# A change to a kernel

A Trainium2 kernel in raw Bass. Each change is traced through the code before it is run; then its result is given, and at the end why.

## The inputs

The reference program's inputs, by name, type and shape:

~~~text
x: float32 [3125, 256]
src: int32 [50000]
dst: int32 [50000]
edge_attr_64: float32 [50000, 64]
L0_gnn_W1: float32 [256, 256]
L0_gnn_b1: float32 [256]
L0_gnn_W2: float32 [256, 256]
L0_gnn_b2: float32 [256]
L0_gnn_W3: float32 [256, 256]
L0_gnn_b3: float32 [256]
L1_gnn_Wv: float32 [256, 256]
L1_gnn_bv: float32 [256]
L1_gnn_wq: float32 [256]
L1_gnn_bq: float32 []
L1_gnn_wk: float32 [256]
L1_gnn_bk: float32 []
L2_gnn_eps: float32 []
L2_gnn_ee_w1: float32 [64, 256]
L2_gnn_ee_b1: float32 [256]
L2_gnn_ee_w2: float32 [256, 256]
L2_gnn_ee_b2: float32 [256]
L2_gnn_w1: float32 [256, 1024]
L2_gnn_b1: float32 [1024]
L2_gnn_g1: float32 [1024]
L2_gnn_be1: float32 [1024]
L2_gnn_w2: float32 [1024, 1024]
L2_gnn_b2: float32 [1024]
L2_gnn_g2: float32 [1024]
L2_gnn_be2: float32 [1024]
L2_gnn_w3: float32 [1024, 256]
L2_gnn_b3: float32 [256]
L2_gnn_bn_g: float32 [256]
L2_gnn_bn_b: float32 [256]
L3_gnn_W1: float32 [256, 256]
L3_gnn_a1_src: float32 [256]
L3_gnn_a1_dst: float32 [256]
L3_gnn_b1: float32 [256]
L3_gnn_W2: float32 [256, 256]
L3_gnn_a2_src: float32 [256]
L3_gnn_a2_dst: float32 [256]
L3_gnn_b2: float32 [256]
~~~

## The kernel

This version passes the check below. Parts that the changes do not touch are left out, as marked.

~~~python
import numpy as np
from contextlib import ExitStack
import concourse.bass as bass
from concourse import mybir
F32 = mybir.dt.float32
# ... lines 6 to 11 stand in the diff
N, D, E, EDIM, HID = 3125, 256, 50000, 64, 1024
P = 125
NB = N // P
NPAIR = E // (2 * P)
PAD = 128
LO = 2048.0
BIG = 1e30
LN_EPS = 1e-5
SLOPE = 0.2
# ... lines 21 to 26 stand in the diff
def sb_of(nc, ctx):
    return lambda name, shape, dt: ctx.enter_context(nc.sbuf_tensor(name, shape, dt))
def sem_of(nc, ctx):
    def sem(name):
        TAKEN.append(nc.alloc_semaphore(name))
        return TAKEN[-1]
    return sem
def recycle(nc):
    nc.clear_and_free_semaphores(TAKEN)
    TAKEN.clear()
# ... lines 37 to 43 stand in the diff
        pairs_i = sb("pairs_i", [H, 2, 2 * P], I32)
        pairs = sb("pairs", [H, 2, 2 * P], F32)
        ext = sb("ext", [H, 4], F32)
        diag = sb("diag", [H, 4, H], F32)
# ... lines 48 to 81 stand in the diff
                pool.memset(k.ident[:], 0.0)
                pool.drain()
                pool.affine_select(out=k.ident[:], in_=k.ident[:], compare_op=ALU.not_equal, fill=1.0, base=0,
                                   pattern=[[-1, 128]], channel_multiplier=1)
# ... lines 86 to 93 stand in the diff
                dve.tensor_reduce(ext[:, 0:2], pairs[:], AX.X, ALU.min)
                dve.tensor_reduce(ext[:, 2:4], pairs[:], AX.X, ALU.max)
                dve.wait_ge(s_tab, 1)
                dve.tensor_copy(k.ident16[:], k.ident[0:P, 0:P])
                dve.drain()
# ... lines 99 to 121 stand in the diff
                for s in range(4):
# ... lines 123 to 240 stand in the diff
                dve.drain()
                dve.tensor_tensor(w_in[0:EDIM, 0, :], w_in[0:EDIM, 0, :], w_hi[0:EDIM], ALU.subtract)
                dve.tensor_copy(w_low[EDIM:128], w_in[EDIM:128, 1, :])
                dve.drain()
                dve.tensor_scalar(w_low[0:EDIM], w_in[0:EDIM, 0, :], LO, None, ALU.mult)
                dve.tensor_tensor(w_in[B_LO:B_LO + 1, 1, :], w_in[B_LO:B_LO + 1, 1, :], w_low[B_LO:B_LO + 1], ALU.subtract)
                dve.drain()
                dve.tensor_scalar(w_low[B_LO:B_LO + 1], w_in[B_LO:B_LO + 1, 1, :], LO, None, ALU.mult)
                dve.drain().then_inc(s_set, 1)
# ... lines 250 to 298 stand in the diff
                act.preload_act_table(ACT.Relu)
                act.wait_ge(s_set, 2)
# ... lines 301 to 361 stand in the diff
                        if bank == 4 or bank == 6:
# ... lines 363 to 385 stand in the diff
    with eng.Fori(1, NG) as it:
        for i in range(GB):
            step(it * GB + i, i)
    for i in range(tail):
        step(NB + i, i)
def at(s, lag, first=0):
# ... lines 392 to 401 left out
def stage_first_split(nc, k, ring, parts):
    with ExitStack() as ctx:
        sb, sem = sb_of(nc, ctx), sem_of(nc, ctx)
        g = sb("first_g", [P, NB, D], F32)
        s_deg, s_root, s_g, s_hi = sem("f_deg"), sem("f_root"), sem("f_g"), sem("f_hi")
        with nc.Block() as block:
# ... lines 408 to 412 left out
            def _(act):
                act.wait_ge(s_deg, 1)
                act.activation(k.dinv[:], k.deg1[:], ACT.Sqrt).then_inc(s_root, 1)
                for n, (src, out) in enumerate(zip(groups_of(g), groups_of(parts))):
                    act.wait_ge(s_g, n + 1)
                    act.mul(out[:, :, 0:D], src, 1.0 / LO).then_inc(s_hi, 1)
            @block.vector
            def _(dve):
                dve.tensor_scalar(k.deg1[:], k.deg[:], 1.0, None, ALU.add).then_inc(s_deg, 1)
# ... lines 422 to 426 left out
                for n in range(NG + 1):
                    if n < NG:
                        scale = k.dinv_lo[:, n * GB:(n + 1) * GB].unsqueeze(2).to_broadcast([P, GB, D])
                        dve.tensor_tensor(groups_of(g)[n], groups_of(k.xs)[n], scale, ALU.mult).then_inc(s_g, 1)
# ... lines 431 to 445 left out
        self.passes = 0
# ... lines 447 to 449 left out
def stage_aggregate(nc, k, name, ring, last_pass, parts, finish, w, bias, out_parts=None, rb1=None, eps=None):
    gin = finish == "gin"
    with ExitStack() as ctx:
        sb0, sem0 = sb_of(nc, ctx), sem_of(nc, ctx)
        sb = lambda n, s, d: sb0(f"{name}_{n}", s, d)
        sem = lambda n: sem0(f"{name}_{n}")
        a_ring = ring.tile
        before = ring.passes * NG * 16
# ... lines 458 to 465 left out
        s_w, s_agg, s_zlo, s_z, s_tr, s_zt, s_y, s_post = (sem(x) for x in (
# ... lines 467 to 478 left out
        with nc.Block() as block:
            @block.sync
            def _(sp):
                sp.dma_start(wt[:], w.rearrange("(h p) n -> p h n", h=2)).then_inc(s_w, 16)
                sp.dma_start(brow[:], row_bcast(bias, P, D)).then_inc(s_w, 16)
                if gin:
                    sp.dma_start(rb1row[:], row_bcast(rb1, P, D)).then_inc(s_w, 16)
                    sp.dma_start(eps1[:], row_bcast(eps, P, 1)).then_inc(s_w, 16)
# ... lines 487 to 502 left out
            def _(pe):
                pe.wait_ge(s_w, 16 * nw)
                def step(s, i, it=None):
                    if at(s, 0):
                        pe.wait_ge(ring.loaded[i], before + 16 if it is None else it * 16 + (before + 16))
                        bank = BANK3[i]
# ... lines 509 to 522 left out
                    if at(s, 2):
# ... lines 524 to 527 left out
                        for h in range(2):
                            mm = pe.matmul(ps_y, zt[:, j, h, :], wt[:, h, :], start=(h == 0), stop=(h == 1))
# ... lines 530 to 619 left out
        sb = lambda n, s, d: sb0(f"{name}_{n}", s, d)
        sem = lambda n: sem0(f"{name}_{n}")
# ... lines 622 to 626 left out
        base = sb("base", [P, 2], F32)
        shift = sb("shift", [P, NB], F32)
# ... lines 629 to 631 left out
        s_w, s_x, s_tr, s_xt, s_y, s_h, s_var, s_root, s_wt, s_shift, s_q, s_seen = (sem(x) for x in (
            "w", "x", "tr", "xt", "y", "h", "var", "root", "wt", "shift", "q", "seen"))
# ... lines 634 to 764 left out
        sem = lambda n: sem_of(nc, ctx)(f"{name}_{n}")
        g = sb_of(nc, ctx)(f"{name}_g", [P, 2, GB, D], F32)
        s_var, s_root, s_x, s_g, s_hi, s_lo = (sem(x) for x in ("var", "root", "x", "g", "hi", "lo"))
# ... lines 768 to 803 left out
        sb = lambda n, s, d: sb0(f"{name}_{n}", s, d)
        sem = lambda n: sem0(f"{name}_{n}")
# ... lines 806 to 821 left out
        s_w, s_qmax, s_tr, s_diag, s_bc, s_r, s_e, s_x, s_p, s_pv, s_out, s_set = (sem(v) for v in (
            "w", "qmax", "tr", "diag", "bc", "r", "e", "x", "p", "pv", "out", "set"))
# ... lines 824 to 828 left out
        def chunk(tile, c):
            return tile[0:P, c // GB, :, (c % GB) * P:(c % GB + 1) * P]
# ... lines 831 to 850 left out
                def body(g, last_mask):
                    for n in range(NG):
                        if not last_mask:
                            sp.wait_ge(s_max, g * NB + (NB + GB * (n + 1) + 1))
                            sp.dma_start(masks[:, n], piece(k.m_dram, g + 2, n)).then_inc(s_mask[n], 16)
                        sp.wait_ge(s_p, g * NB + GB * (n + 1))
                        sp.dma_start(counts[:, n], piece(k.a_dram, g + 1, n)).then_inc(s_cnt[n], 16)
# ... lines 858 to 868 left out
                def body(g, first, last):
                    act.wait_ge(s_bc, g + 1)
                    if not first:
                        act.wait_ge(s_e, g * NB)
                    for r in range(2):
                        many, one = spread(r)
                        act.copy(rrow[:, r, 0:4, :], many)
                        act.copy(rrow[:, r, 4, :], one)
                    act.drain().then_inc(s_r, 1)
                    for c in range(NB):
                        if not (first and c < E_SLOTS):
                            act.wait_ge(s_x, g * NB + (c - E_SLOTS + 1))
                        m = e_slot(c)
                        act.activation(e[:, m, 0, :], rrow[:, 0].rearrange("p j n -> p (j n)"), ACT.Exp,
                                       bias=k.q[:, c:c + 1])
                        act.activation(e[:, m, 1, :], rrow[:, 1].rearrange("p j n -> p (j n)"), ACT.Exp,
                                       bias=k.q_slope[:, c:c + 1]).then_inc(s_e, 1)
                        if c == 2 and not first and finish == "relu":
                            relus(g - 1)
# ... lines 888 to 952 left out
                def body(g, first, last):
                    for c in range(NB):
                        dve.wait_ge(s_e, g * NB + (c + 1))
                        m = e_slot(c)
                        if c == 0 and not first:
                            dve.wait_ge(s_p, g * NB)
                        if c >= 2:
                            dve.wait_ge(s_p, g * NB + (c - 1))
                        dve.tensor_tensor(x[:, c % 2].rearrange("p j n -> p (j n)"), e[:, m, 0, :], e[:, m, 1, :],
                                          ALU.max).then_inc(s_x, 1)
                        if not last:
                            for n in maxima(c):
                                greatest(g + 1, n)
                        if c % GB == 0:
                            dve.wait_ge(s_cnt[c // GB], g * 16 + 16)
                        if not (first and c < P_SLOTS):
                            dve.wait_ge(s_pv, g * NB + (c - P_SLOTS + 1))
                        if c == 1 and not first:
                            take(g - 1)
                        dve.wait_ge(s_x, g * NB + (c + 1))
                        dve.scalar_tensor_tensor(p[:, p_slot(c)], x[:, c % 2], 1.0, chunk(counts, c), ALU.min,
                                                 ALU.mult).then_inc(s_p, 1)
                        if 2 <= c < 2 + GB and not first:
                            settle(g - 1, c - 2)
                        if c == AHEAD - 1 and not last:
                            dve.drain().then_inc(s_qmax, 1)
                        if c == AHEAD + 2 and not last:
                            limits(g + 1)
# ... lines 981 to 1004 left out
                def body(g, first, last):
                    for c in range(NB):
                        pe.wait_ge(s_p, g * NB + (c + 1))
                        for j in range(GB):
                            if c == 0 and not first:
                                pe.wait_ge(s_out, (g - 1) * GB + (j + 1))
                            mm = pe.matmul(k.ps[0:P, j, 0:D + 1], p[:, p_slot(c), j, :], k.h[:, c, :],
                                           start=(c == 0), stop=(c == NB - 1))
                        mm.then_inc(s_pv, 1)
                        if c == AHEAD and not last:
                            turn(g + 1)
                        if c == AHEAD + 2 and not last:
                            rows(g + 1)
# ... lines 1018 to 1020 left out
def stage_mlp(nc, k, w):
    KH = HID // 128
    US, WS = 16.0, 64.0
    W2_SLOTS = 4
    with ExitStack() as ctx:
        sb, sem = sb_of(nc, ctx), sem_of(nc, ctx)
# ... lines 1027 to 1031 left out
        rows = sb("m_rows", [P, 2, HID], F32)
# ... lines 1033 to 1046 left out
        s_w, s_in, s_tr0, s_ht = sem("m_w"), sem("m_in"), sem("m_tr0"), sem("m_ht")
# ... lines 1048 to 1055 left out
        s_win = [sem(f"m_win{n}") for n in range(W2_SLOTS)]
# ... lines 1057 to 1067 left out
        with nc.Block() as block:
# ... lines 1069 to 1185 left out
            def _(act):
# ... lines 1187 to 1197 left out
                def turned(l, b, high=False):
                    for c in range(KH):
                        if c % 4 == 0:
                            act.wait_ge(s_tr[l], b * 2 + (c // 4 + 1))
                        act.activation(ut_hi[:, c, :] if high else ut[:, l, c, :], ps_u[:, c // 4, c % 4, :], ACT.Relu,
                                       bias=cols[:, 2 * l + 1, c:c + 1],
                                       scale=cols[:, 2 * l, c:c + 1]).then_inc(s_uhi if high else s_ut[l], 1)
# ... lines 1205 to 1212 left out
                def part(b, begin, end):
# ... lines 1214 to 1238 left out
            def _(dve):
                def scales(l, b):
                    dve.bn_aggr(mv[:, l, :], st[:, l] if l < 2 else st3[:])
                    dve.drain()
                    dve.tensor_scalar(rs[:, l, 0:1], mv[:, l, 1:2], LN_EPS, None, ALU.add).then_inc(s_var[l], 1)
# ... lines 1244 to 1246 left out
                def add_bias(l, b, halves, begin=False):
# ... lines 1248 to 1254 left out
                    part = slice(halves[0] * 512, (halves[-1] + 1) * 512)
                    dve.scalar_tensor_tensor(u[:, l, part].rearrange("p (m n) -> p m n", m=many),
# ... lines 1257 to 1259 left out
                                             ALU.add).then_inc(s_read[l], 1)
# ... lines 1261 to 1268 left out
                def bring(b, begin=False):
                    if not begin:
                        dve.wait_ge(s_tr0, b)
                    dve.tensor_scalar(hin[:], blk(k.y, b), 1.0, None, ALU.mult).then_inc(s_in, 1)
                def out(b):
                    dve.wait_ge(s_mm[2], b + 1)
                    dve.tensor_tensor(r3[:], ps_3, rows3[:, 0, :], ALU.add).then_inc(s_read[2], 1)
# ... lines 1276 to 1291 left out
                def low(b):
                    for m in range(2):
                        half = slice(m * 4, (m + 1) * 4)
                        dve.wait_ge(s_ut[0], b * KH + 4 * (m + 1))
                        dve.tensor_tensor(ut_lo[:, half], ut[:, 0, half], ut_hi[:, half],
                                          ALU.subtract).then_inc(s_ulo, 1)
                def before():
                    bring(0, begin=True)
                    dve.wait_ge(s_w, 16 * 9)
# ... lines 1301 to 1304 left out
                    for c in range(KH):
                        dve.wait_ge(s_whi, c + 1)
                        dve.scalar_tensor_tensor(w2_lo[:, c], w2_in[:, c % W2_SLOTS], WS, w2_hi[:, c], ALU.mult,
                                                 ALU.subtract).then_inc(s_wlo, 1)
                def part(b, begin, end):
# ... lines 1310 to 1325 left out
def stage_last(nc, k, out):
    with ExitStack() as ctx:
        sem = sem_of(nc, ctx)
        s_var, s_root, s_norm, s_store = sem("o_var"), sem("o_root"), sem("o_norm"), sem("o_store")
        rows = out.rearrange("(b p) d -> p b d", p=P)
        with nc.Block() as block:
# ... lines 1332 to 1343 left out
            def _(sp):
                for n in range(NG):
                    sp.wait_ge(s_norm, n + 1)
                    sp.dma_start(rows[:, n * GB:(n + 1) * GB], groups_of(k.xs)[n]).then_inc(s_store, 16)
                sp.wait_ge(s_store, 16 * NG)
def program(nc, ins, outs):
    TAKEN.clear()
    with ExitStack() as ctx:
        sb = sb_of(nc, ctx)
        k = Core()
# ... lines 1354 to 1376 stand in the diff
            ring = Ring(nc, gcn, "a_ring")
            stage_first_split(nc, k, ring, pa)
            stage_aggregate(nc, k, "g1", ring, False, pa, "gcn", ins["W1T"], ins["L0_gnn_b1"], out_parts=pb)
            stage_aggregate(nc, k, "g2", ring, False, pb, "gcn", ins["W2T"], ins["L0_gnn_b2"], out_parts=pa)
# ... lines 1381 to 1415 left out
def kernel(**inputs):
# ... lines 1417 to 1425 left out
    ins = {n: nc.dram_tensor("in_" + n, v.shape, mybir.dt.from_np(v.dtype), kind="ExternalInput").ap()
# ... lines 1427 to 1431 left out
~~~

## The check

Each version is built for the chip and then run in the instruction-level simulator with its race detector on. The run must end, and the outputs must be finite and agree with the reference within bounds. A version can fail by a data race, a semaphore race, a deadlock, NaN or inf, wrong values, a read of memory that it has not written, or a refusal by the build. The simulator fills memory that was never written with NaN and refuses most reads of bytes that still belong to an earlier tile. The race detector takes semaphore waits and drains, with what follows from them, as order. Queue order serves between TensorE's matmuls and transposes, except in the row-tile case below; on another engine it does not order a compute instruction's write after an earlier compute instruction's read, whatever the distance. It also counts as data races, when nothing orders them, two engines on one PSUM bank and 32-partition quadrant, reads included; two matmuls from different row tiles of one tiling mode into one bank and quadrant; and two Pool instructions in which different Q7 cores both read or both write the same 16 partitions, the cores being counted from each operand's start partition. A wait on an engine's compute instruction covers its earlier compute instructions. Most reads of SBUF or PSUM bytes last written under another tensor's name are refused, padding included.

## Change 1, to the kernel above

~~~diff
--- before.py
+++ after.py
@@ -6,6 +6,7 @@
 F16 = mybir.dt.float16
 BF16 = mybir.dt.bfloat16
 I32 = mybir.dt.int32
+U16 = mybir.dt.uint16
 ALU = mybir.AluOpType
 ACT = mybir.ActivationFunctionType
 AX = mybir.AxisListType
@@ -21,6 +22,9 @@
 GB = 5
 NG = NB // GB
 CENTER = 1562
+W, ROW, PASSES = 42, 126, 3
+KEY, FIRST_HIGH = 2600, 13
+MID, MAGIC, LOT = 62, 1.5 * 2 ** 23, 10
 TAKEN = []
 class Core:
     pass
@@ -37,7 +41,7 @@
     nc.all_engine_barrier()
 def row_bcast(vec, parts, n):
     return bass.AP(vec.tensor, vec.offset, [[0, parts], [1, n]])
-def stage_windows(nc, k, dst):
+def stage_windows(nc, k, dst, srcT, dstT):
     with ExitStack() as ctx:
         sb, sem = sb_of(nc, ctx), sem_of(nc, ctx)
         H = NPAIR // 2
@@ -48,34 +52,55 @@
         ones = sb("ones_w", [H, NB], F32)
         blk_lo = sb("blk_lo", [NB, 1], F32)
         blk_hi = sb("blk_hi", [NB, 1], F32)
+        blk_end = sb("blk_end", [NB, 1], F32)
         pair_id = sb("pair_id", [NB, 2, H], F32)
         meets = sb("meets", [NB, 2, H], F32)
+        begin = sb("begin", [NB, 2, H], F32)
+        end = sb("end", [NB, 2, H], F32)
         cand = sb("cand", [NB, 2, 2, H], F32)
-        lohi = sb("lohi", [NB, 2], F32)
-        lohi_i = sb("lohi_i", [NB, 2], I32)
-        s_in, s_tab, s_diag, s_row, s_win, s_out = (sem(x) for x in (
-            "w_in", "w_tables", "w_diag", "w_rows", "w_windows", "w_out"))
+        wide = sb("wide", [NB, 1], F32)
+        fits = sb("fits", [NB, 1], F32)
+        lohi = sb("lohi", [NB, 3], F32)
+        lohi_i = sb("lohi_i", [NB, 3], I32)
+        place_i = sb("place_i", [NB, H, 2], I32)
+        base = sb("base_w", [NB, H, 2], F32)
+        ids_i = sb("ids_i", [P, 2, 2 * NPAIR], I32)
+        src_f = sb("src_f", [P, 2 * NPAIR], F32)
+        high = sb("src_high", [P, 2 * NPAIR], F32)
+        low = sb("src_low", [P, 2 * NPAIR], F16)
+        cut = sb("dst_cut", [P, 2, 2 * NPAIR], F32)
+        lo_iota = sb("lo_iota", [P, PAD], F16)
+        s_in, s_tab, s_diag, s_row, s_win, s_out, s_ids = (sem(x) for x in (
+            "w_in", "w_tables", "w_diag", "w_rows", "w_windows", "w_out", "w_ids"))
         rows = k.ps[0:NB, 0, 0:4 * H].rearrange("p (s h) -> p s h", s=4)
         with nc.Block() as block:
             @block.sync
             def _(sp):
                 sp.dma_start(pairs_i[:], dst.rearrange("(p a e) -> p a e", a=2, e=2 * P)).then_inc(s_in, 16)
+                sp.dma_start(ids_i[:, 0], srcT).then_inc(s_ids, 16)
+                sp.dma_start(ids_i[:, 1], dstT).then_inc(s_ids, 16)
                 sp.wait_ge(s_win, 1)
                 sp.dma_start(k.windows_dram, lohi_i[:]).then_inc(s_out, 16)
-                sp.wait_ge(s_out, 16)
-                sp.dma_start(k.windows[:, 0:2 * NB], k.windows_dram.rearrange("b s -> (b s)")[None, :]).then_inc(s_out, 16)
-                sp.wait_ge(s_out, 32)
+                sp.dma_start(k.place_dram, place_i[:].rearrange("b h a -> b (h a)")).then_inc(s_out, 16)
+                sp.dma_start(k.base_dram, base[:].rearrange("b h a -> b (h a)")).then_inc(s_out, 16)
+                sp.wait_ge(s_out, 48)
+                sp.dma_start(k.windows[:, 0:3 * NB], k.windows_dram.rearrange("b s -> (b s)")[None, :]).then_inc(s_out, 16)
+                sp.dma_start(k.place[:, 0, :], k.place_dram[0:1]).then_inc(s_out, 16)
+                sp.dma_start(k.base[:, 0, :], row_bcast(k.base_dram[0], P, NPAIR)).then_inc(s_out, 16)
+                sp.wait_ge(s_out, 48 + 3 * 16)
             @block.gpsimd
             def _(pool):
-                pool.memset(k.src_iota[:], 9999.0)
-                pool.drain()
-                pool.iota(k.src_iota[:, :, 0:P], pattern=[[P, NB], [1, P]], base=-CENTER, channel_multiplier=0,
+                pool.iota(k.t_iota[:], pattern=[[KEY, NB], [1, W]], base=0, channel_multiplier=0,
+                          allow_small_or_imprecise_dtypes=True)
+                pool.iota(lo_iota[:], pattern=[[1, PAD]], base=-MID, channel_multiplier=0,
                           allow_small_or_imprecise_dtypes=True)
                 pool.iota(k.dst_iota[:], pattern=[[1, P]], base=0, channel_multiplier=0,
                           allow_small_or_imprecise_dtypes=True)
                 pool.iota(blk_lo[:], pattern=[[0, 1]], base=0, channel_multiplier=P,
                           allow_small_or_imprecise_dtypes=True)
                 pool.iota(blk_hi[:], pattern=[[0, 1]], base=P, channel_multiplier=P,
+                          allow_small_or_imprecise_dtypes=True)
+                pool.iota(blk_end[:], pattern=[[0, 1]], base=P - 1, channel_multiplier=P,
                           allow_small_or_imprecise_dtypes=True)
                 pool.iota(pair_id[:], pattern=[[1, 2], [2, H]], base=1, channel_multiplier=0,
                           allow_small_or_imprecise_dtypes=True)
@@ -86,8 +111,13 @@
                 pool.drain().then_inc(s_tab, 1)
             @block.vector
             def _(dve):
+                def low_ones(tiles):
+                    for n in tiles:
+                        part = slice(n * LOT, (n + 1) * LOT)
+                        dve.tensor_tensor(k.lo_hot[:, part, :], lo_iota[:].unsqueeze(1).to_broadcast([P, LOT, PAD]),
+                                          low[:, part].unsqueeze(2).to_broadcast([P, LOT, PAD]), ALU.is_equal)
                 dve.memset(ones[:], 1.0)
-                dve.memset(k.windows[:, 2 * NB:], 0)
+                dve.memset(k.windows[:, 3 * NB:], 0)
                 dve.wait_ge(s_in, 16)
                 dve.tensor_copy(pairs[:], pairs_i[:])
                 dve.drain()
@@ -99,23 +129,48 @@
                 for s in range(4):
                     dve.tensor_scalar(diag[:, s, :], k.ident[0:H, 0:H], ext[:, s:s + 1], None, ALU.mult)
                 dve.drain().then_inc(s_diag, 1)
+                dve.wait_ge(s_ids, 32)
+                dve.tensor_scalar(src_f[:], ids_i[:, 0], float(-MID), None, ALU.add)
+                dve.tensor_scalar(k.dst_f[:], ids_i[:, 1], float(-CENTER), None, ALU.add)
+                dve.tensor_scalar(cut[:, 0], ids_i[:, 1], 2000.0, None, ALU.min)
+                dve.tensor_scalar(cut[:, 1], ids_i[:, 1], 1000.0, None, ALU.max)
+                dve.drain()
+                dve.tensor_scalar(high[:], src_f[:], 1.0 / P, MAGIC, ALU.mult, ALU.add)
+                dve.drain()
+                dve.tensor_scalar(high[:], high[:], MAGIC, None, ALU.subtract)
+                dve.drain()
+                dve.scalar_tensor_tensor(low[:], high[:], float(-P), src_f[:], ALU.mult, ALU.add)
+                for n in range(2):
+                    dve.scalar_tensor_tensor(k.key[:, n], high[:], float(KEY), cut[:, n], ALU.mult, ALU.add)
+                dve.drain()
                 dve.wait_ge(s_row, 1)
                 dve.tensor_scalar(meets[:], rows[:, 2:4, :], blk_lo[:, 0:1], None, ALU.is_ge)
+                dve.tensor_scalar(begin[:], rows[:, 0:2, :], blk_lo[:, 0:1], blk_lo[:, 0:1], ALU.max, ALU.subtract)
+                dve.tensor_scalar(end[:], rows[:, 2:4, :], blk_end[:, 0:1], blk_lo[:, 0:1], ALU.min, ALU.subtract)
                 dve.drain()
                 dve.scalar_tensor_tensor(meets[:], rows[:, 0:2, :], blk_hi[:, 0:1], meets[:], ALU.is_lt, ALU.mult)
+                dve.scalar_tensor_tensor(end[:], end[:], 0.5 - W, begin[:], ALU.add, ALU.is_gt)
                 dve.drain()
                 dve.scalar_tensor_tensor(cand[:, 0], pair_id[:], float(NPAIR + 1), meets[:], ALU.subtract, ALU.mult)
                 dve.tensor_tensor(cand[:, 1], pair_id[:], meets[:], ALU.mult)
+                dve.tensor_tensor(end[:], end[:], meets[:], ALU.mult)
                 dve.drain()
                 dve.tensor_reduce(lohi[:, 0:1], cand[:, 0], AX.XY, ALU.min)
                 dve.tensor_reduce(lohi[:, 1:2], cand[:, 1], AX.XY, ALU.max)
+                dve.tensor_reduce(wide[:], end[:], AX.XY, ALU.max)
                 dve.drain()
                 dve.tensor_scalar(lohi[:, 0:1], lohi[:, 0:1], float(NPAIR), float(NPAIR - 1), ALU.add, ALU.min)
+                dve.tensor_scalar(fits[:], wide[:], -1.0, 1.0, ALU.mult, ALU.add)
+                dve.tensor_scalar(lohi[:, 2:3], wide[:], float(PASSES - 1), 1.0, ALU.mult, ALU.add)
                 dve.drain()
                 dve.scalar_tensor_tensor(lohi[:, 1:2], lohi[:, 0:1], 1.0, lohi[:, 1:2], ALU.add, ALU.max)
+                dve.tensor_scalar(begin[:], begin[:], float(ROW - W), fits[:, 0:1], ALU.min, ALU.mult)
                 dve.drain()
                 dve.tensor_copy(lohi_i[:], lohi[:])
+                dve.tensor_copy(place_i[:].rearrange("b h a -> b a h"), begin[:])
+                dve.tensor_scalar(base[:].rearrange("b h a -> b a h"), begin[:], blk_lo[:, 0:1], None, ALU.add)
                 dve.drain().then_inc(s_win, 1)
+                low_ones(range(2 * NPAIR // LOT))
             @block.tensor
             def _(pe):
                 pe.wait_ge(s_diag, 1)
@@ -123,118 +178,132 @@
                     mm = pe.matmul(rows[:, s, :], ones[:, :], diag[:, s, :], start=(s == 0), stop=True,
                                    skip_group_check=True)
                 mm.then_inc(s_row, 1)
-def stage_edges(nc, k, srcT, dstT, eaT, ee_w1, ee_b1, x):
+def stage_edges(nc, k, eaT, ee_w1, ee_b1, x):
     SCALE = 16.0
     B_HI, B_LO = EDIM, 96
     with ExitStack() as ctx:
         sb, sem = sb_of(nc, ctx), sem_of(nc, ctx)
-        ids_i = sb("ids_i", [P, 2, 2 * NPAIR], I32)
-        src_f = sb("src_f", [P, 2 * NPAIR], F32)
-        dst_f = sb("dst_f", [P, 2 * NPAIR], F32)
+        dst_row = sb("dst_row", [P, P], F16)
         dst_blk = sb("dst_blk", [P, P], F16)
-        src_hot = sb("src_hot", [P, 2, NB, PAD], F16)
-        dst_hot = sb("dst_hot", [P, 2, P], F16)
-        sum_hot = sb("sum_hot", [P, 2, P], F16)
+        marks = sb("marks", [P, 2, 2, NB, W], F16)
+        dst_hot = sb("dst_hot", [P, 2, 2, P], F16)
         ea = sb("ea", [128, 2, 2 * P], F32)
-        f_hilo = sb("f_hilo", [128, 2, P], F16)
-        f_low = sb("f_low", [B_LO + 1, 2, P], F16)
+        f_hilo = sb("f_hilo", [128, 2, 2, P], F16)
+        f_low = sb("f_low", [B_LO + 1, 2, 2, P], F16)
         w_in = sb("w_in_e", [128, 2, D], F32)
         w_hi = sb("w_hi_e", [128, D], F16)
         w_low = sb("w_low_e", [128, D], F16)
-        r_hi = sb("r_hi", [P, 2, D + 1], F16)
-        r_lo = sb("r_lo", [P, 2, D], F16)
+        r_hi = sb("r_hi", [P, 2, 2, D + 1], F16)
+        r_lo = sb("r_lo", [P, 2, 2, D], F16)
         zero = sb("zero_e", [P, 512], F16)
         a_out = sb("a_out", [128, N], F16)
         m_out = sb("m_out", [128, N], BF16)
         e_out = sb("e_out", [P, D], F32)
-        s_ids, s_w, s_set, s_store, s_mstore = (sem(x) for x in ("e_ids", "e_w", "e_set", "e_store", "e_mstore"))
-        s_ea, s_fhi, s_flo, s_mlp, s_rhi, s_rlo, s_hot, s_acc, s_out_a, s_out_v, s_free, s_masks, s_mfree = (sem(x) for x in (
-            "e_ea", "e_fhi", "e_flo", "e_mlp", "e_rhi", "e_rlo", "e_hot", "e_acc", "e_out_a", "e_out_v", "e_free", "e_masks",
-            "e_mfree"))
-        s_used = [sem("e_used0"), sem("e_used1")]
-        s_sumhot = sem("e_sumhot")
+        s_w, s_set, s_store, s_mstore = (sem(x) for x in ("e_w", "e_set", "e_store", "e_mstore"))
+        s_ea, s_fhi, s_flo, s_mlp, s_rhi, s_rlo, s_marks, s_used, s_acc, s_out_a, s_out_v, s_free, s_masks, s_mfree = (
+            sem(x) for x in ("e_ea", "e_fhi", "e_flo", "e_mlp", "e_rhi", "e_rlo", "e_marks", "e_used", "e_acc", "e_out_a",
+                             "e_out_v", "e_free", "e_masks", "e_mfree"))
+        s_table, s_tabled = sem("e_table"), sem("e_tabled")
         s_seen, s_ready = sem("e_seen"), sem("e_ready")
         s_x = sem("e_x")
         mlp = k.ps[0:P, 7, :].rearrange("p (i f) -> p i f", i=2)
         esum = k.ps[0:P, 6, 128:128 + D + 1]
-        def chunk(c):
-            return k.ps[:, c // 4, (c % 4) * P:(c % 4 + 1) * P]
         def next_window(eng, regs, b):
             for n, reg in enumerate(regs):
-                eng.reg_load(reg, k.windows[0:1, 2 * b + n:2 * b + n + 1] if isinstance(b, int)
-                             else k.windows[0:1, bass.ds(b * 2 + n, 1)])
+                eng.reg_load(reg, k.windows[0:1, 3 * b + n:3 * b + n + 1] if isinstance(b, int)
+                             else k.windows[0:1, bass.ds(b * 3 + n, 1)])
         def window_regs(eng, name):
-            regs = [eng.alloc_register(f"{name}_window_{n}") for n in ("lo", "hi")]
+            regs = [eng.alloc_register(f"{name}_window_{n}") for n in ("lo", "hi", "passes")]
             next_window(eng, regs, 0)
             return regs
         def window(eng, regs, b):
             lo = eng.snap(regs[0], min_val=0, max_val=NPAIR - 1)
             hi = eng.snap(regs[1], min_val=1, max_val=NPAIR)
+            passes = eng.snap(regs[2], min_val=1, max_val=PASSES)
             next_window(eng, regs, b + 1)
-            return lo, hi
+            return lo, hi, passes
         def slot_of(tile, t):
             return tile[:, bass.ds(t % 2, 1)].rearrange("p a (i e) -> p (a i) e", i=2)
+        def pair_of(tile, t):
+            return tile[:, bass.ds(t % 2, 1)].rearrange("p a i e -> p (a i) e")
+        def one_of(tile, t, i):
+            return tile[:, bass.ds(t % 2, 1), i, :].rearrange("p a e -> p (a e)")
+        def marks_of(t, i):
+            return marks[:, bass.ds(t % 2, 1), i].rearrange("p a c n -> p (a c) n")
         def dram(t, b):
             return t[b] if isinstance(b, int) else t[bass.ds(b, 1)].rearrange("a p n -> (a p) n")
+        def table_row(tile, b):
+            return tile[:, b % 2, :] if isinstance(b, int) else tile[:, bass.ds(b % 2, 1), :].rearrange("p a n -> p (a n)")
         with nc.Block() as block:
             @block.sync
             def _(sp):
-                sp.dma_start(ids_i[:, 0], srcT).then_inc(s_ids, 16)
-                sp.dma_start(ids_i[:, 1], dstT).then_inc(s_ids, 16)
                 for half in range(2):
                     sp.dma_start(w_in[half * EDIM:(half + 1) * EDIM, 0, :], ee_w1).then_inc(s_w, 16)
                 sp.wait_ge(s_set, 1)
                 for row in (B_HI, B_LO):
                     sp.dma_start(w_in[row:row + 1, 1, :], ee_b1[None, :]).then_inc(s_w, 16)
-                sp.dma_start(k.xs[:], x.rearrange("(b p) d -> p b d", p=P)).then_inc(s_x, 16)
                 regs = window_regs(sp, "sp")
                 done = sp.alloc_register("sp_pairs")
                 sp.reg_mov(done, 0)
+                def bring(first):
+                    t = sp.snap(done)
+                    sp.wait_ge(s_flo, t + 1)
+                    sp.wait_ge(s_fhi, t * 2 + 2)
+                    sp.wait_ge(s_ea, t * 16 + 16)
+                    sp.dma_start(ea[:, bass.ds(t % 2, 1)].rearrange("p a e -> p (a e)"),
+                                 eaT[:, bass.ds(first, 2 * P)]).then_inc(s_ea, 16)
+                    sp.reg_add(done, done, 1)
                 with sp.Fori(0, NB) as b:
-                    lo, hi = window(sp, regs, b)
-                    with sp.Fori(lo, hi) as j:
-                        t = sp.snap(done)
-                        sp.wait_ge(s_flo, t + 1)
-                        sp.wait_ge(s_fhi, t * 2 + 2)
-                        sp.wait_ge(s_ea, t * 16 + 16)
-                        sp.dma_start(ea[:, bass.ds(t % 2, 1)].rearrange("p a e -> p (a e)"),
-                                     eaT[:, bass.ds(j * (2 * P), 2 * P)]).then_inc(s_ea, 16)
-                        sp.reg_add(done, done, 1)
+                    lo, hi, passes = window(sp, regs, b)
+                    with sp.Fori(0, passes):
+                        with sp.Fori(lo, hi) as j:
+                            bring(j * (2 * P))
+                with sp.Fori(0, 2) as n:
+                    bring(n * (2 * P))
                 t = sp.snap(done)
-                sp.wait_ge(s_flo, t + 1)
-                sp.wait_ge(s_fhi, t * 2 + 2)
                 sp.wait_ge(s_ea, t * 16 + 16)
-                sp.dma_start(ea[:, bass.ds(t % 2, 1)].rearrange("p a e -> p (a e)"), eaT[:, 0:2 * P]).then_inc(s_ea, 16)
-                sp.wait_ge(s_ea, t * 16 + 32)
                 sp.sem_inc(s_seen, 1)
-                sp.wait_ge(s_x, 16)
             @block.gpsimd
             def _(pool):
-                with pool.Fori(0, NB) as b:
+                pool.dma_start(k.place[:, 1, :], k.place_dram[1:2]).then_inc(s_table, 16)
+                pool.dma_start(k.base[:, 1, :], row_bcast(k.base_dram[1], P, NPAIR)).then_inc(s_table, 16)
+                pool.dma_start(k.xs[:], x.rearrange("(b p) d -> p b d", p=P)).then_inc(s_x, 16)
+                pool.wait_ge(s_table, 32)
+                pool.sem_inc(s_tabled, 1)
+                def body(b, more):
                     pool.wait_ge(s_out_a, b * 2 + 4)
                     pool.wait_ge(s_out_v, b * 2 + 4)
                     pool.sem_inc(s_seen, 1)
                     pool.dma_start(dram(k.a_dram, b), a_out[:]).then_inc(s_store, 16)
                     pool.dma_start(dram(k.e_dram, b), e_out[:]).then_inc(s_store, 16)
+                    if more:
+                        pool.dma_start(table_row(k.place, b), k.place_dram[bass.ds(b + 2, 1)]).then_inc(s_table, 16)
+                        pool.dma_start(table_row(k.base, b), k.base_dram[bass.ds(b + 2, 1)].to_broadcast([P, NPAIR])
+                                       ).then_inc(s_table, 16)
                     pool.wait_ge(s_store, b * 32 + 32)
                     pool.sem_inc(s_free, 1)
+                    if more:
+                        pool.wait_ge(s_table, b * 32 + 64)
+                        pool.sem_inc(s_tabled, 1)
                     pool.wait_ge(s_masks, b + 1)
                     pool.sem_inc(s_seen, 1)
                     pool.dma_start(dram(k.m_dram, b), m_out[:]).then_inc(s_mstore, 16)
                     pool.wait_ge(s_mstore, b * 16 + 16)
                     pool.sem_inc(s_mfree, 1)
+                with pool.Fori(0, NB - 2) as b:
+                    body(b, True)
+                for b in range(NB - 2, NB):
+                    body(b, False)
+                pool.wait_ge(s_x, 16)
             @block.vector
             def _(dve):
                 dve.memset(w_in[EDIM:128, 1, :], 0.0)
                 dve.drain().then_inc(s_set, 1)
                 dve.memset(zero[:], 0.0)
-                dve.memset(r_hi[:, :, D:D + 1], 1.0)
+                dve.memset(r_hi[:, :, :, D:D + 1], 1.0)
                 dve.memset(f_low[B_HI:B_LO], 1.0)
                 dve.memset(f_low[B_LO:B_LO + 1], 1.0 / LO)
-                dve.tensor_scalar(dst_blk[:], k.dst_iota[0:P], float(-CENTER), None, ALU.add)
-                dve.wait_ge(s_ids, 32)
-                dve.tensor_scalar(src_f[:], ids_i[:, 0], float(-CENTER), None, ALU.add)
-                dve.tensor_scalar(dst_f[:], ids_i[:, 1], float(-CENTER), None, ALU.add)
+                dve.tensor_scalar(dst_row[:], k.dst_iota[0:P], float(-CENTER), None, ALU.add)
                 dve.wait_ge(s_w, 64)
                 dve.tensor_copy(w_hi[:], w_in[:, 0, :])
                 dve.tensor_scalar(w_in[EDIM:128, 1, :], w_in[EDIM:128, 1, :], SCALE, None, ALU.mult)
@@ -250,49 +319,62 @@
                 regs = window_regs(dve, "dve")
                 done = dve.alloc_register("dve_pairs")
                 dve.reg_mov(done, 0)
-                def low_features(t):
-                    dve.wait_ge(s_fhi, t * 2 + 6)
-                    dve.scalar_tensor_tensor(f_hilo[EDIM:128], slot_of(ea[EDIM:128], t), SCALE, f_hilo[EDIM:128], ALU.mult,
-                                             ALU.subtract).then_inc(s_flo, 1)
+                def low_features(t, n):
+                    dve.wait_ge(s_fhi, t * 2 + (6 + 2 * n))
+                    dve.scalar_tensor_tensor(pair_of(f_hilo[EDIM:128], t + n), slot_of(ea[EDIM:128], t + n), SCALE,
+                                             pair_of(f_hilo[EDIM:128], t + n), ALU.mult, ALU.subtract).then_inc(s_flo, 1)
                 def masks(b):
                     dve.wait_ge(s_out_a, b * 2 + 4)
                     dve.wait_ge(s_out_v, b * 2 + 4)
                     dve.wait_ge(s_mfree, b + 1)
                     dve.tensor_scalar(m_out[:], a_out[:], 0.0, -BIG, ALU.is_equal, ALU.mult)
                     dve.drain().then_inc(s_masks, 1)
-                def body(b, first=False):
-                    lo, hi = window(dve, regs, b)
-                    with dve.Fori(lo, hi) as j:
-                        t = dve.snap(done)
-                        for i in range(2):
-                            dve.wait_ge(s_used[i], t + 1)
-                            dve.wait_ge(s_sumhot, t + 1)
-                            dve.tensor_scalar(dst_hot[:, i, :], dst_blk[:], dst_f[:, bass.ds(j * 2 + i, 1)], None, ALU.is_equal)
-                            dve.tensor_scalar(src_hot[:, i], k.src_iota[0:P], src_f[:, bass.ds(j * 2 + i, 1)], None,
-                                              ALU.is_equal).then_inc(s_hot, 1)
-                        dve.wait_ge(s_rhi, t + 1)
-                        dve.scalar_tensor_tensor(r_lo[:], mlp[:], 0.0, r_hi[:, :, 0:D], ALU.max,
-                                                 ALU.subtract).then_inc(s_rlo, 1)
-                        dve.wait_ge(s_hot, t * 2 + 2)
-                        dve.tensor_scalar(sum_hot[:], dst_hot[:], 1.0, None, ALU.mult).then_inc(s_sumhot, 1)
-                        dve.reg_add(done, done, 1)
-                        low_features(dve.snap(done))
-                    dve.tensor_scalar(dst_blk[:], dst_blk[:], float(P), None, ALU.add)
-                    dve.drain()
-                    if not first:
+                def body(b, half):
+                    lo, hi, passes = window(dve, regs, b)
+                    if half != "begin":
+                        dve.wait_ge(s_tabled, b)
+                    dve.tensor_scalar(dst_blk[:], dst_row[:], 1.0, None, ALU.mult)
+                    dve.tensor_scalar(dst_row[:], dst_row[:], float(P), None, ALU.add)
+                    dve.drain()
+                    with dve.Fori(0, passes):
+                        with dve.Fori(lo, hi) as j:
+                            t = dve.snap(done)
+                            base = table_row(k.base, b)[:, bass.ds(j, 1)]
+                            dve.wait_ge(s_used, t + 1)
+                            dve.wait_ge(s_acc, t + 1)
+                            for i in range(2):
+                                dve.tensor_scalar(one_of(dst_hot, t, i), dst_blk[:], k.dst_f[:, bass.ds(j * 2 + i, 1)], None,
+                                                  ALU.is_equal)
+                                dve.tensor_scalar(marks_of(t, i), k.t_iota[:], base,
+                                                  k.key[:, int(half == "high"), bass.ds(j * 2 + i, 1)], ALU.add,
+                                                  ALU.is_equal).then_inc(s_marks, 1)
+                            dve.wait_ge(s_rhi, t + 1)
+                            dve.scalar_tensor_tensor(pair_of(r_lo, t), mlp[:], 0.0, pair_of(r_hi, t)[:, :, 0:D], ALU.max,
+                                                     ALU.subtract).then_inc(s_rlo, 1)
+                            low_features(t, 2)
+                            dve.reg_add(done, done, 1)
+                        dve.drain()
+                        dve.tensor_scalar(dst_blk[:], dst_blk[:], 4000.0, None, ALU.add)
+                        dve.tensor_scalar(table_row(k.base, b), table_row(k.base, b), float(W), None, ALU.add)
+                        dve.drain()
+                    if half != "begin":
                         masks(b - 1)
                     dve.wait_ge(s_free, b + 1)
                     t = dve.snap(done)
-                    dve.wait_ge(s_acc, t * 2 + 2)
-                    dve.tensor_copy(a_out[:, 16 * P:24 * P].rearrange("p (k n) -> p k n", k=2),
-                                    k.ps[:, 4:6, 0:4 * P]).then_inc(s_out_v, 1)
-                    dve.tensor_copy(a_out[:, 24 * P:], chunk(24))
+                    dve.wait_ge(s_acc, t + 2)
+                    dve.tensor_copy(a_out[:, 16 * P:24 * P].rearrange("p (k c n) -> p k c n", k=2, c=4),
+                                    k.ps[:, 4:6, 0:4 * ROW].rearrange("p k (c n) -> p k c n", c=4)[:, :, :, 0:P]
+                                    ).then_inc(s_out_v, 1)
+                    dve.tensor_copy(a_out[:, 24 * P:], k.ps[:, 6, 0:P])
                     dve.tensor_copy(col(k.deg, b), esum[:, D:D + 1])
                     dve.tensor_scalar(e_out[:], esum[:, 0:D], 1.0 / SCALE, None, ALU.mult).then_inc(s_out_v, 1)
-                low_features(dve.snap(done))
-                body(0, first=True)
-                with dve.Fori(1, NB) as b:
-                    body(b)
+                for n in range(2):
+                    low_features(dve.snap(done), n)
+                body(0, "begin")
+                with dve.Fori(1, FIRST_HIGH) as b:
+                    body(b, "low")
+                with dve.Fori(FIRST_HIGH, NB) as b:
+                    body(b, "high")
                 masks(NB - 1)
             @block.scalar
             def _(act):
@@ -301,61 +383,69 @@
                 regs = window_regs(act, "act")
                 done = act.alloc_register("act_pairs")
                 act.reg_mov(done, 0)
-                def high_features(t):
-                    act.wait_ge(s_mlp, t * 2 + 2)
-                    act.wait_ge(s_ea, t * 16 + 32)
+                def high_features(t, n):
+                    if n == 2:
+                        act.wait_ge(s_mlp, t + 2)
+                    act.wait_ge(s_ea, t * 16 + (32 + 16 * n))
                     act.sem_inc(s_ready, 1)
-                    act.activation(f_hilo[:], slot_of(ea, t), ACT.Copy, scale=SCALE).then_inc(s_fhi, 1)
-                    act.activation(f_low[0:EDIM], slot_of(ea[0:EDIM], t), ACT.Copy, scale=SCALE / LO).then_inc(s_fhi, 1)
+                    act.activation(pair_of(f_hilo, t + n), slot_of(ea, t + n), ACT.Copy, scale=SCALE).then_inc(s_fhi, 1)
+                    act.activation(pair_of(f_low[0:EDIM], t + n), slot_of(ea[0:EDIM], t + n), ACT.Copy,
+                                   scale=SCALE / LO).then_inc(s_fhi, 1)
                 def body(b, first=False):
-                    lo, hi = window(act, regs, b)
-                    with act.Fori(lo, hi) as j:
-                        t = act.snap(done)
-                        act.wait_ge(s_acc, t * 2 + 2)
-                        act.wait_ge(s_mlp, t * 2 + 4)
-                        act.activation(r_hi[:, :, 0:D], mlp[:], ACT.Relu).then_inc(s_rhi, 1)
-                        act.reg_add(done, done, 1)
-                        high_features(act.snap(done))
+                    lo, hi, passes = window(act, regs, b)
+                    with act.Fori(0, passes):
+                        with act.Fori(lo, hi) as j:
+                            t = act.snap(done)
+                            act.wait_ge(s_acc, t + 1)
+                            act.wait_ge(s_mlp, t + 2)
+                            act.activation(pair_of(r_hi, t)[:, :, 0:D], mlp[:], ACT.Relu).then_inc(s_rhi, 1)
+                            high_features(t, 2)
+                            act.reg_add(done, done, 1)
                     if not first:
                         act.wait_ge(s_masks, b)
                     act.wait_ge(s_free, b + 1)
                     t = act.snap(done)
-                    act.wait_ge(s_acc, t * 2 + 2)
+                    act.wait_ge(s_acc, t + 2)
                     for m in range(2):
-                        act.copy(a_out[:, 8 * m * P:8 * (m + 1) * P].rearrange("p (k n) -> p k n", k=2),
-                                 k.ps[:, 2 * m:2 * m + 2, 0:4 * P]).then_inc(s_out_a, 1)
-                high_features(act.snap(done))
+                        act.copy(a_out[:, 8 * m * P:8 * (m + 1) * P].rearrange("p (k c n) -> p k c n", k=2, c=4),
+                                 k.ps[:, 2 * m:2 * m + 2, 0:4 * ROW].rearrange("p k (c n) -> p k c n", c=4)[:, :, :, 0:P]
+                                 ).then_inc(s_out_a, 1)
+                for n in range(2):
+                    high_features(act.snap(done), n)
                 body(0, first=True)
                 with act.Fori(1, NB) as b:
                     body(b)
             @block.tensor
             def _(pe):
-                pe.sem_inc(s_mlp, 2)
+                pe.sem_inc(s_mlp, 1)
+                pe.sem_inc(s_used, 2)
                 pe.sem_inc(s_acc, 2)
                 pe.sem_inc(s_out_a, 2)
                 pe.sem_inc(s_out_v, 2)
                 pe.sem_inc(s_flo, 2)
                 pe.sem_inc(s_ea, 16)
-                pe.sem_inc(s_sumhot, 1)
                 pe.sem_inc(s_fhi, 4)
                 pe.sem_inc(s_free, 1)
                 pe.sem_inc(s_mfree, 1)
-                pe.sem_inc(s_used[0], 1)
-                pe.sem_inc(s_used[1], 1)
                 pe.wait_ge(s_set, 2)
                 regs = window_regs(pe, "pe")
                 done = pe.alloc_register("pe_pairs")
                 pe.reg_mov(done, 0)
-                def edge_mlp(t):
-                    pe.wait_ge(s_flo, t + 3)
+                place_reg = pe.alloc_register("pe_place")
+                shift = pe.alloc_register("pe_shift")
+                def edge_mlp(t, n):
+                    pe.wait_ge(s_flo, t + (3 + n))
                     for i in range(2):
-                        pe.matmul(mlp[:, i], f_hilo[:, i, :], w_hi[:], start=True, stop=False,
+                        pe.matmul(mlp[:, i], one_of(f_hilo, t + n, i), w_hi[:], start=True, stop=False,
                                   skip_group_check=True)
-                        pe.matmul(mlp[:, i], f_low[:, i, :], w_low[0:B_LO + 1], start=False, stop=True,
-                                  skip_group_check=True).then_inc(s_mlp, 1)
-                edge_mlp(pe.snap(done))
-                with pe.Fori(0, NB) as b:
-                    lo, hi = window(pe, regs, b)
+                        mm = pe.matmul(mlp[:, i], one_of(f_low, t + n, i), w_low[0:B_LO + 1], start=False, stop=True,
+                                       skip_group_check=True)
+                    mm.then_inc(s_mlp, 1)
+                def body(b, begin=False):
+                    lo, hi, passes = window(pe, regs, b)
+                    pe.reg_mov(shift, 0)
+                    if not begin:
+                        pe.wait_ge(s_tabled, b)
                     for bank in range(7):
                         if bank == 0 or bank == 2:
                             pe.wait_ge(s_out_a, b * 2 + (1 + bank // 2))
@@ -363,23 +453,35 @@
                             pe.wait_ge(s_out_v, b * 2 + (bank // 2 - 1))
                         pe.matmul(k.ps[:, bank, :], zero[:, 0:128], zero[:], start=True, stop=True,
                                   skip_group_check=True)
-                    with pe.Fori(lo, hi) as j:
-                        t = pe.snap(done)
-                        for i in range(2):
-                            pe.wait_ge(s_hot, t * 2 + (i + 1))
-                            for c in range(NB):
-                                mm = pe.matmul(chunk(c), src_hot[:, i, c, :], dst_hot[:, i, :], start=False, stop=False,
-                                               skip_group_check=True)
-                            mm.then_inc(s_used[i], 1)
-                        pe.wait_ge(s_rlo, t + 1)
-                        pe.wait_ge(s_sumhot, t + 2)
-                        for i in range(2):
-                            pe.matmul(esum, sum_hot[:, i, :], r_hi[:, i, :], start=False, stop=False,
-                                      skip_group_check=True)
-                            pe.matmul(esum[:, 0:D], sum_hot[:, i, :], r_lo[:, i, :], start=False, stop=False,
-                                      skip_group_check=True).then_inc(s_acc, 1)
-                        pe.reg_add(done, done, 1)
-                        edge_mlp(pe.snap(done))
+                    with pe.Fori(0, passes):
+                        with pe.Fori(lo, hi) as j:
+                            t = pe.snap(done)
+                            pe.reg_load(place_reg, table_row(k.place, b)[:, bass.ds(j, 1)])
+                            pe.reg_add(place_reg, place_reg, shift)
+                            place = pe.snap(place_reg, min_val=0, max_val=ROW - W)
+                            for i in range(2):
+                                pe.wait_ge(s_marks, t * 2 + (i + 1))
+                                hot = k.lo_hot[:, bass.ds(j * 2 + i, 1), :].rearrange("p a n -> p (a n)")
+                                for bank in range(7):
+                                    c0, c1 = 4 * bank, min(4 * bank + 4, NB)
+                                    out = k.ps[:, bank, 0:(c1 - c0) * ROW].rearrange("p (c n) -> p c n", n=ROW)
+                                    mm = pe.matmul(out[:, :, bass.ds(place, W)], hot, marks_of(t, i)[:, c0:c1, :], start=False,
+                                                   stop=False, skip_group_check=True)
+                            mm.then_inc(s_used, 1)
+                            pe.wait_ge(s_rlo, t + 1)
+                            edge_mlp(t, 1)
+                            for i in range(2):
+                                pe.matmul(esum, one_of(dst_hot, t, i), one_of(r_hi, t, i), start=False, stop=False,
+                                          skip_group_check=True)
+                                mm = pe.matmul(esum[:, 0:D], one_of(dst_hot, t, i), one_of(r_lo, t, i), start=False,
+                                               stop=False, skip_group_check=True)
+                            mm.then_inc(s_acc, 1)
+                            pe.reg_add(done, done, 1)
+                        pe.reg_add(shift, shift, W)
+                edge_mlp(pe.snap(done), 0)
+                body(0, begin=True)
+                with pe.Fori(1, NB) as b:
+                    body(b)
 def in_steps(eng, step, tail):
     for i in range(GB):
         step(i, i)
@@ -1354,23 +1456,29 @@
         k.ps = ctx.enter_context(nc.psum_tensor("ps", [128, 8, 512], F32))
         k.ident = sb("ident", [128, 128], F32)
         k.ident16 = sb("ident16", [P, P], F16)
-        k.windows = sb("windows", [1, 2 * (NB + 1)], I32)
+        k.windows = sb("windows", [1, 3 * (NB + 1)], I32)
         k.deg, k.deg1, k.dinv, k.dinv_lo, k.rstd, k.mean, k.q, k.kk, k.q_slope = (sb(v, [P, NB], F32) for v in (
             "deg", "deg1", "dinv", "dinv_lo", "rstd", "mean", "q", "kk", "q_slope"))
         k.xs = sb("xs", [P, NB, D], F32)
         k.stats = sb("stats", [P, NB, 6], F32)
         k.mv = sb("mv", [P, NB, 2], F32)
-        k.windows_dram = nc.dram_tensor("windows_dram", (NB, 2), I32).ap()
+        k.windows_dram = nc.dram_tensor("windows_dram", (NB, 3), I32).ap()
+        k.place_dram = nc.dram_tensor("place_dram", (NB, NPAIR), I32).ap()
+        k.base_dram = nc.dram_tensor("base_dram", (NB, NPAIR), F32).ap()
         k.a_dram = nc.dram_tensor("a_dram", (NB, 128, N), F16).ap()
         k.m_dram = nc.dram_tensor("m_dram", (NB, 128, N), BF16).ap()
         k.e_dram = nc.dram_tensor("e_dram", (NB, P, D), F32).ap()
         with ExitStack() as early:
             sbe = sb_of(nc, early)
-            k.src_iota = sbe("src_iota", [128, NB, PAD], F16)
+            k.lo_hot = sbe("lo_hot", [P, 2 * NPAIR, PAD], F16)
+            k.t_iota = sbe("t_iota", [P, NB, W], U16)
+            k.key = sbe("key", [P, 2, 2 * NPAIR], F32)
+            k.dst_f = sbe("dst_f", [P, 2 * NPAIR], F32)
             k.dst_iota = sbe("dst_iota", [128, P], F32)
-            stage_windows(nc, k, ins["dst"])
-            stage_edges(nc, k, ins["srcT"], ins["dstT"], ins["eaT"], ins["L2_gnn_ee_w1"],
-                        ins["L2_gnn_ee_b1"], ins["x"])
+            k.place = sbe("place", [1, 2, NPAIR], I32)
+            k.base = sbe("base", [P, 2, NPAIR], F32)
+            stage_windows(nc, k, ins["dst"], ins["srcT"], ins["dstT"])
+            stage_edges(nc, k, ins["eaT"], ins["L2_gnn_ee_w1"], ins["L2_gnn_ee_b1"], ins["x"])
         with ExitStack() as gcn:
             sbg = sb_of(nc, gcn)
             pa, pb = sbg("parts_a", [P, NB, 2 * D], F16), sbg("parts_b", [P, NB, 2 * D], F16)
~~~

### Trace

1. Hunks, in order.
 - Constants: U16, W=42, ROW=126, PASSES=3, KEY=2600, FIRST_HIGH=13, MID=62, MAGIC, LOT=10.
 - `stage_windows`: loads ids, builds `low`, `k.key`, `k.dst_f`, per-pair `place_i`/`base`, a third window column, and `k.lo_hot`.
 - Its DRAM round trip covers windows, place and base on `s_out`. Pool iotas are added, and `src_iota` goes.
 - `stage_edges` buffers: marks, dst_hot, f_hilo, f_low, r_hi and r_lo become two-slotted, and `dst_row` is new.
 - Semaphores: `s_marks`, one `s_used`, `s_table` and `s_tabled` come in; `s_hot`, `s_sumhot` and `e_ids` go.
 - Loops: SP, DVE, ACT and PE gain a passes loop; SP brings two trailing pairs; Pool refills the place/base rows and loads xs.
 - PE: windowed matmuls into banks 0..6 at 126-wide chunks. `program`: new early tensors.

2. Space per partition. Early tensors: lo_hot 400·128·2 = 102400, t_iota 2100, key 3200, dst_f 1600, dst_iota 500, place 1600, base 1600, about 113000. Printed core tensors add about 28.4K (xs is 25600). The edge stage adds about 35.6K, giving some 177K. The Trainium skill gives about 208 KiB usable, so this leaves wide room.

3. Arithmetic of the split. src 0 gives -62/125 = -0.496, which MAGIC rounds to 0; src 3124 gives 24.496, rounded to 24. `low` lies in -62..62, exact in fp16. `t_iota` tops out at 24·2600+41 = 62441, inside U16. False key match needs a destination difference of 2600. Low blocks cut at 2000 and high blocks at 1000, with base+n at most 3125, so the largest difference is 2125. Neither reaches 2600.

4. Windows. With b=0, a pair spanning 10..30: begin 10, end 30, 30-41.5 > 10 is false, so not wide. A pair starting at 110 is capped to 84 and covers 84..125. Column 125 belongs to the next block, but the copy takes `[:, :, :, 0:P]` and drops it. A wide block has fits=0, place 0 and passes 3, with shift 0, 42, 84. The three passes tile 0..125. `dst_blk` +4000 puts its smallest value at 2438, above the largest `dst_f` of 1562, so esum counts only the first pass.

5. `stage_windows` order. Are `begin`, `end`, `high` rewritten while still being read? Each in-place rewrite has `dve.drain()` between it and readers in earlier instructions: `end` is compared with `begin`, drained, multiplied by meets, drained, and `begin` is scaled two drains later. `lo_iota` precedes the Pool drain that raises `s_tab`. DMAs out wait for `s_win`, reloads wait for `s_out` 48, and the end waits for 96. The third column of the windows tail, 75..77, is memset.

6. Is `lo_hot` complete before the next stage? `low_ones` comes last on DVE with no semaphore. The printed tail of `recycle` includes `nc.all_engine_barrier()`; block exit is not printed, so nothing is charged here.

7. ea and features. s_ea starts at 16; SP at t=0 waits 16, brings data 0 to 32. ACT prologue n=0 waits 32, n=1 waits 48; in the loop data t+2 waits 16t+64, which is 16+16(t+3). SP at t=2 needs s_flo 3 and s_fhi 6, both reached once data 0's features are done. DVE at data d waits 2d+6 = 4+2(d+1). PE for data d waits s_flo d+3 = 2+d+1. The last data are T and T+1, matching SP's two extra brings.

8. mlp and two-slot reuse. s_mlp starts at 1; ACT at t waits t+2, data t computed. ACT rewrites f_hilo slot t%2 for t+2 after the same count. PE writes data t+1 into bank 7 after `s_rlo` t+1, which follows `s_rhi`, so ACT, DVE and PE take bank 7 in turn. For t=2, marks slot 0 needs s_used 3 = 2+1, pair 0 done; dst_hot and r_lo need s_acc 3, the same. At t=1 PE needs features of data 2, which DVE makes in trip 0, depending on edge_mlp(0) and features 0 and 1. No cycle appears.

9. Tables. Body b waits `s_tabled` b; row 1 gives 1, Pool's body b raises it to b+2 after `s_table` b·32+64. Row b%2 is refilled after s_out_a and s_out_v of block b, which follow the drained `table_row` update and PE's last pair.

10. PSUM copies. Bank 0..3 copies by ACT and 4..6 by DVE wait s_acc t+2, covering the pair matmuls. PE clears banks 0, 2, 4, 6 behind s_out counts. Bank 6 holds chunk 24 in 0..125 and esum from 128, no overlap.

11. Block start on DVE: `dve.tensor_scalar(dst_blk[:], dst_row[:], 1.0, ...)` and directly after it `dve.tensor_scalar(dst_row[:], dst_row[:], float(P), ...)`. The first reads all of `dst_row` [P, P]; the second overwrites the same bytes. Is there a drain or wait between? The lines are adjacent; the only `dve.drain()` follows the second. The check says queue order on an engine other than TensorE does not order a write after an earlier read, whatever the distance. This is therefore an unordered read and write.

12. Could that pair be covered as in the old code? The old `dst_blk` increment came after `dve.wait_ge(s_hot, t * 2 + 2)`, a wait on DVE's own reader. The attention stage also waits on DVE's own `s_p` before rewriting `x`. No such wait precedes the `dst_row` increment. The pair executes at b=0 already, on every schedule, in `body(0, "begin")`.

13. Other same-engine rewrites: the `dst_blk` copy at the next block follows the drain after +4000; the base row +W follows a drain; `masks` drains before `a_out` is rewritten. These hold.

14. Weighing: values, counts and space come out consistent, and no deadlock was found. The `dst_row` read followed by an undrained overwrite is met in the first block and is certain. The forecast is a data race on `dst_row`; a build objection to the U16 iota or dynamic PSUM offset is a lesser risk.

Verdict before the run: it fails with a data race (chance of passing: 11 in 100).

### Result

The version passed the check. It also gave the right result on a Trainium2 chip.

## Why change 1 passed

A near version failed with a data race:

~~~text
RaceCondition: Single-core race (core 0)
WRITE(base) without proper synchronization with prior op READ(base) which is DVE instruction #339, but this WRITE is only synchronized with DVE instructions through #334.
[cut]
~~~

From that version to this one (the hunks that bear on the fault; 7 others are left out):

~~~diff
--- before.py
+++ after.py
@@ -348,4 +354,5 @@
                             low_features(t, 2)
                             dve.reg_add(done, done, 1)
+                        dve.drain()
                         dve.tensor_scalar(dst_blk[:], dst_blk[:], 4000.0, None, ALU.add)
                         dve.tensor_scalar(table_row(k.base, b), table_row(k.base, b), float(W), None, ALU.add)
~~~

The easiest place to break is the end of each pass. `table_row(k.base, b)` is rewritten in place by `+ float(W)`, on the engine whose marks instructions have just read `base` as a [P, 1] scalar.

The waits inside a trip reach only the previous trip. `s_rhi` t+1 rests on `s_mlp` t+2, whose matmul for data t follows PE's wait for `s_rlo` t. The trip's own marks reads are therefore not covered.

The near version had no drain there. Its message says a WRITE(base) is synchronized through #334, while the READ is DVE #339. The pair is likely this write and the `i = 1` marks read: counting instructions, r_lo of the previous trip as #334 puts that read five later.

The passing version has `dve.drain()` between the inner loop and the two rewrites. The rule is the check's: drains and waits count as order, and queue order on DVE does not order a write after an earlier read. The other lines traced hold by the counts in steps 7 to 9.

The message does not name the `dst_row` pair, which stands in the passing version; the near version's lines there are not printed. The check's wording taken alone would flag that pair, and the run did not. What exempts it is not printed.

The trace in hindsight. Step 14 went wrong, and the verdict with it; what steps 11 and 12 say of the code is true. It took `dve.tensor_scalar(dst_row[:], dst_row[:], float(P), None, ALU.add)`, straight after the read into `dst_blk`, as a certain race. The steps read the check's sentence on queue order as having no exception, and the pass refutes that certainty. Both instructions walk the same [P, P] elements in the same order, unlike the [P, 1] read of `base`. That difference is a likely reason.

No printed line before the run stated such an exception, so the suspicion was reasonable and its certainty was not. The near version's message names only `base`, but it is cut and that version's `dst_row` lines are not printed, so it does not settle the point.

Step 13 did reach the real risk with "the base row +W follows a drain". It did not show that the trip's waits fall one trip short, which makes that drain necessary. The recounts in steps 3, 4, 7, 8 and 9 agree with the code.

To carry over. When a loop's per-partition scalar table is updated in place after the loop on the engine that read it, count how far the trip's waits reach and look for a drain that covers the last trip's reads. An adjacent read and in-place rewrite of identical elements on VectorE passed here, so it should not be forecast as a certain race.
